# Joining the block-boundary edge sums to the block accumulators on the Vector engine instead of through the PE

A Trainium2 kernel in Tile, reviewed for correctness before it was run.

## The reference

~~~python
import numpy as np
import jax
import jax.numpy as jnp
def _softmax(x, axis=-1):
    return jax.nn.softmax(x, axis=axis)
def _gelu(x):
    return jax.nn.gelu(x, approximate=True)
def _silu(x):
    return jax.nn.silu(x)
def _sigmoid(x):
    return jax.nn.sigmoid(x)
def _layernorm(x, axis=-1, eps=1e-05):
    m = jnp.mean(x, axis=axis, keepdims=True)
    v = jnp.var(x, axis=axis, keepdims=True)
    return (x - m) / jnp.sqrt(v + eps)
def _scatter_add(tgt, idx, src, axis=0):
    return tgt.at[idx].add(src)
def _segment_sum(src, seg, n):
    return jax.ops.segment_sum(src, seg, n)
kernel_name = 'mk_gnn_preln_d1_gnn_r8_57709c'
def setup_inputs(seed: int=0):
    np.random.seed(seed)
    _w = jnp.asarray
    def _rec_inputs():
        import jax
        import jax.numpy as jnp
        _gk = jax.random.key(seed)
        x = -0.0003713 + 1 * jax.random.normal(jax.random.fold_in(_gk, 1), (12500, 128), jnp.float32)
        src = jax.random.randint(jax.random.fold_in(_gk, 2), (200000,), 0, 12500, jnp.int32)
        dst = jax.random.randint(jax.random.fold_in(_gk, 3), (200000,), 0, 12500, jnp.int32)
        _o = jnp.argsort(dst, stable=True)
        src = src[_o]
        dst = dst[_o]
        return (x, src, dst)
    x, src, dst = _rec_inputs()
    def _L0_gnn_setup():
        import jax, jax.numpy as jnp
        import numpy as np
        N, E, D, H = (12500, 75000, 128, 512)
        key = jax.random.key(seed)
        ks = jax.random.split(key, 9)
        s = 0.05
        return {'z': jax.random.normal(ks[0], (N, D), dtype=jnp.float32), 'edge_index': jax.random.randint(ks[1], (2, E), 0, N, dtype=jnp.int64), 'Wg': jax.random.normal(ks[2], (D, D), dtype=jnp.float32) * s, 'Ws': jax.random.normal(ks[3], (D, D), dtype=jnp.float32) * s, 'bg': jnp.zeros((D,), dtype=jnp.float32), 'W1': jax.random.normal(ks[4], (D, H), dtype=jnp.float32) * s, 'b1': jnp.zeros((H,), dtype=jnp.float32), 'W2': jax.random.normal(ks[5], (H, H), dtype=jnp.float32) * s, 'b2': jnp.zeros((H,), dtype=jnp.float32), 'W3': jax.random.normal(ks[6], (H, D), dtype=jnp.float32) * s, 'b3': jnp.zeros((D,), dtype=jnp.float32)}
    _L0_gnn_all = _L0_gnn_setup()
    _L0_gnn_in = {k: v for k, v in _L0_gnn_all.items() if k in ('Wg', 'Ws', 'bg', 'W1', 'b1', 'W2', 'b2', 'W3', 'b3')}
    del _L0_gnn_all
    return {'x': x, 'src': src, 'dst': dst, 'L0_gnn_Wg': _L0_gnn_in['Wg'], 'L0_gnn_Ws': _L0_gnn_in['Ws'], 'L0_gnn_bg': _L0_gnn_in['bg'], 'L0_gnn_W1': _L0_gnn_in['W1'], 'L0_gnn_b1': _L0_gnn_in['b1'], 'L0_gnn_W2': _L0_gnn_in['W2'], 'L0_gnn_b2': _L0_gnn_in['b2'], 'L0_gnn_W3': _L0_gnn_in['W3'], 'L0_gnn_b3': _L0_gnn_in['b3']}
def reference(x, src, dst, L0_gnn_Wg, L0_gnn_Ws, L0_gnn_bg, L0_gnn_W1, L0_gnn_b1, L0_gnn_W2, L0_gnn_b2, L0_gnn_W3, L0_gnn_b3):
    import jax
    import jax.numpy as jnp
    def _L0_gnn_ref(z, edge_index, Wg, Ws, bg, W1, b1, W2, b2, W3, b3):
        import jax, jax.numpy as jnp
        import numpy as np
        N, E, D, H = (12500, 75000, 128, 512)
        src, dst = (edge_index[0], edge_index[1])
        n = z.shape[0]
        msgs = z[src]
        agg = jax.ops.segment_sum(msgs, dst, num_segments=n)
        deg = jax.ops.segment_sum(jnp.ones((src.shape[0],), z.dtype), dst, num_segments=n)
        agg = agg / jnp.maximum(deg, 1.0)[:, None]
        h = jax.nn.relu(agg @ Wg + z @ Ws + bg)
        h = jnp.tanh(h @ W1 + b1)
        h = jnp.tanh(h @ W2 + b2)
        return h @ W3 + b3
    edge_index = jnp.stack([src, dst])
    h = jnp.maximum(_layernorm(x, axis=-1), 0.0)
    x = x + _L0_gnn_ref(h, edge_index, L0_gnn_Wg, L0_gnn_Ws, L0_gnn_bg, L0_gnn_W1, L0_gnn_b1, L0_gnn_W2, L0_gnn_b2, L0_gnn_W3, L0_gnn_b3)
    return x
_drawn_inputs = setup_inputs
def setup_inputs(seed=0):
    import zlib
    import numpy as np
    out = dict(_drawn_inputs(seed))
    spreads = {'L0_gnn_bg': (0.0, 0.1),
     'L0_gnn_b1': (0.0, 0.1),
     'L0_gnn_b2': (0.0, 0.1),
     'L0_gnn_b3': (0.0, 0.1)}
    factors = {}
    for name, (base, spread) in spreads.items():
        noise = np.random.default_rng([zlib.crc32(name.encode()), seed]).standard_normal(out[name].shape)
        drawn = base * np.exp(spread * noise) if base else spread * noise
        out[name] = jnp.asarray(drawn.astype(out[name].dtype))
    for name, factor in factors.items():
        out[name] = (out[name] * factor).astype(out[name].dtype)
    return out
~~~

## The kernel before

This version passed the check below.

Parts that the change does not touch are left out, as marked.

~~~python
from contextlib import ExitStack
import concourse.bass as bass
import concourse.tile as tile
from concourse import mybir
from concourse._compat import with_exitstack
F32 = mybir.dt.float32
BF16 = mybir.dt.bfloat16
I32 = mybir.dt.int32
U8 = mybir.dt.uint8
AF = mybir.ActivationFunctionType
ALU = mybir.AluOpType
AX = mybir.AxisListType
PSUM = bass.MemoryType.PSUM
P = 128
EPS = 1e-5
CPR = 16
BLK = 512
PIECE = 14
GRP = 8
NRAW = 10
RAW0 = 256
STEP = 40
AHEAD = 44
SLOW0 = 160
EACH = 72
TOGETHER = 4
LOADS = 32
LATE = 12
LEAD = 16
QUICK = 1312
WINDOWS = ((0, 144), (1496, 88), (1536, 56), (1552, 40))
W_RAW = 160
W_MAX = max(W_RAW, *(w for _, w in WINDOWS))
NCOPY = 4
GPIECE = 16
GAHEAD = 3
def windowed(ctx, tc, x, src, dst, Wg, Ws, bg, W1, b1, W2, b2, W3, b3, out, flag):
    nc = tc.nc
    N, D = x.shape
    (E,) = src.shape
    H = W1.shape[1]
    HM = H // P
    NT = -(-N // P)
    NP = NT * P
    ROW = CPR * P
    NROW = -(-E // ROW)
    FULL = E // ROW
    REST = E - FULL * ROW
    NCH = -(-E // P)
    LAST = E - (NCH - 1) * P
    NCOL = NROW * CPR
# ... lines 52 to 68 left out
    def window(c):
# ... lines 70 to 72 left out
        return per * c + first(w), w
    blocks, n = [], 0
    for w in [BLK] * (N // BLK - 1) + [BLK // 2] + [P] * 2 + [P - 16]:
        blocks.append((n, w))
        n += w
    blocks.append((n, N - n))
    assert 0 < N - n <= P
    dram = ctx.enter_context(tc.tile_pool(name="dram", bufs=1, space=bass.MemoryType.DRAM))
    const = ctx.enter_context(tc.tile_pool(name="const", bufs=1))
    raws = ctx.enter_context(tc.tile_pool(name="raws", bufs=1))
    rows_one = ctx.enter_context(tc.tile_pool(name="rows_one", bufs=4))
    rows_in = ctx.enter_context(tc.tile_pool(name="rows_in", bufs=AHEAD))
    ps_c = ctx.enter_context(tc.tile_pool(name="ps_c", bufs=1, space=PSUM))
    ps_a = ctx.enter_context(tc.tile_pool(name="ps_a", bufs=2, space=PSUM))
    ps_m = ctx.enter_context(tc.tile_pool(name="ps_m", bufs=3, space=PSUM))
    ps_b = ctx.enter_context(tc.tile_pool(name="ps_b", bufs=1, space=PSUM))
    ps_t = ctx.enter_context(tc.tile_pool(name="ps_t", bufs=1, space=PSUM))
    rsrc = const.tile([P, NRAW, GRP], I32, name="rsrc")
    rdst = const.tile([P, NRAW, GRP], I32, name="rdst")
# ... lines 92 to 95 left out
    jp = const.tile([P, P], I32, name="jp")
    nc.gpsimd.iota(jp, pattern=[[1, P]], base=0, channel_multiplier=-1)
    lane_i = const.tile([P, W_MAX], I32, name="lane_i")
    nc.gpsimd.iota(lane_i, pattern=[[1, W_MAX]], base=0, channel_multiplier=0)
    row_i = const.tile([P, NROW], I32, name="row_i")
    nc.gpsimd.iota(row_i, pattern=[[per * CPR, NROW]], base=0, channel_multiplier=0)
    q_i = const.tile([P, CPR], I32, name="q_i")
    nc.gpsimd.iota(q_i, pattern=[[per, CPR]], base=first(WINDOWS[0][1]), channel_multiplier=0)
    raw_rows = []
    for g in range(NRAW):
        t = raws.tile([P, GRP, D], F32, name=f"raw{g}")
# ... lines 107 to 112 left out
    ident = const.tile([P, P], F32, name="ident")
    nc.vector.tensor_scalar(ident, jp, 0.0, None, op0=ALU.is_equal)
    ones = const.tile([P, P], BF16, name="ones")
    nc.vector.memset(ones, 1.0)
    eps = const.tile([P, 1], F32, name="eps")
    nc.vector.memset(eps, EPS)
    shared = ps_c.tile([P, BLK], F32, name="shared")
# ... lines 120 to 123 left out
    htab = dram.tile([NP, D], F32, name="htab")
    scol = const.tile([P, NCOL], I32, name="scol")
    dloc = const.tile([P, NCOL], F32, name="dloc")
    def spread(f, k):
        return f[:, :, None].to_broadcast([P, k, D])
    def centre(pool, xt, k, stats, bufs=2):
        nc.vector.tensor_reduce(stats[:, 0], xt, AX.X, ALU.add)
        nc.vector.scalar_tensor_tensor(xt, spread(stats[:, 0], k), -1.0 / D, xt, op0=ALU.mult, op1=ALU.add)
        sq = pool.tile([P, k, D], F32, name=f"sq{k}", bufs=bufs)
        if bufs > 1:
            nc.scalar.activation(sq, xt, AF.Square)
        else:
            nc.vector.tensor_tensor(sq, xt, xt, op=ALU.mult)
        nc.vector.tensor_reduce(stats[:, 1], sq, AX.X, ALU.add)
    def factors(stats):
        nc.scalar.activation(stats[:, 1], stats[:, 1], AF.Sqrt, bias=eps, scale=1.0 / D)
        nc.vector.reciprocal(stats[:, 1], stats[:, 1])
    def scale(h, xt, k, stats):
        nc.vector.scalar_tensor_tensor(h, xt, 0.0, spread(stats[:, 1], k), op0=ALU.max, op1=ALU.mult)
    with tc.tile_pool(name="setup", bufs=1) as sp, tc.tile_pool(name="ln", bufs=2) as ln:
        def indices(name, a, pad, keep):
            r = sp.tile([NROW, ROW], I32, name="idx_raw")
# ... lines 146 to 151 left out
            rf = sp.tile([NROW, ROW], F32, name="idx_f")
            nc.vector.tensor_copy(rf, r)
            for q0 in range(0, CPR, 4):
                p = ps_m.tile([P, 4, P], F32, name="pm")
                for q in range(4):
                    nc.tensor.transpose(p[:, q, :NROW], rf[:, (q0 + q) * P : (q0 + q + 1) * P], ident[:NROW, :NROW])
                keep(q0, p[:, :, :NROW].rearrange("p q r -> p r q"))
        def by_row(t):
# ... lines 160 to 162 left out
        def keep_dst(q0, p):
            nc.vector.tensor_tensor(
                by_row(dloc)[:, :, q0 : q0 + 4], p, by_row(low)[:, :, q0 : q0 + 4], op=ALU.subtract
            )
        pieces = [(0, 4), (4, PIECE - 4)] + [(t, min(PIECE, NT - t)) for t in range(PIECE, NT, PIECE)]
        for i, (t0, k) in enumerate(pieces):
            xt = ln.tile([P, PIECE, D], F32, name="xt", bufs=3)
            whole = min(N - t0 * P, k * P) // P
            rest = min(N - t0 * P, k * P) - whole * P
            if rest:
                nc.vector.memset(xt[:, whole, :], 0.0)
# ... lines 174 to 178 left out
            stats = ps_a.tile([P, BLK], F32, name="agg")[:, : 2 * k].rearrange("p (s t) -> p s t", s=2)
# ... lines 180 to 182 left out
            h = ln.tile([P, PIECE, D], F32, name="h")
            scale(h[:, :k], xt, k, stats)
            nc.sync.dma_start(htab[t0 * P : (t0 + k) * P, :].rearrange("(t p) d -> p t d", p=P), h[:, :k])
        low = sp.tile([P, NCOL], F32, name="low")
        nc.vector.tensor_copy(row_f, row_i)
        nc.vector.tensor_tensor(
            by_row(low), row_f[:, :, None].to_broadcast([P, NROW, CPR]), q_i[:, None, :].to_broadcast([P, NROW, CPR]),
            op=ALU.add,
        )
        for c0, w in WINDOWS[1:]:
            v = low[:, c0:]
            nc.vector.tensor_scalar(v, v, float(first(w) - window(c0 - 1)[0] + per * (c0 - 1)), None, op0=ALU.add)
        indices("dst", dst, 2 * N, keep_dst)
        steps, at = (t[:, RAW0:RAW1].rearrange("p (u k) -> p u k", k=STEP) for t in (dloc, low))
        nc.vector.scalar_tensor_tensor(
            steps[:, :, :GRP], rdst, float(first(WINDOWS[0][1]) - first(W_RAW, per * GRP)),
            at[:, :, :1].to_broadcast([P, NRAW, GRP]), op0=ALU.add, op1=ALU.subtract,
        )
    wg = const.tile([P, D], F32, name="wg")
    nc.scalar.dma_start(wg, Wg)
    ws = const.tile([P, D], F32, name="ws")
    nc.scalar.dma_start(ws, Ws)
    w1 = const.tile([P, H], F32, name="w1")
    nc.scalar.dma_start(w1, W1)
    w2 = const.tile([P, HM, H], F32, name="w2")
    nc.scalar.dma_start(w2, W2.rearrange("(k p) f -> p k f", p=P))
    w3 = const.tile([P, HM, D], F32, name="w3")
    nc.scalar.dma_start(w3, W3.rearrange("(k p) f -> p k f", p=P))
    bgc = const.tile([P, 1], F32, name="bgc")
    nc.scalar.dma_start(bgc, bg.rearrange("(p o) -> p o", o=1))
    b1c = const.tile([P, HM], F32, name="b1c")
    b2c = const.tile([P, HM], F32, name="b2c")
# ... lines 215 to 217 left out
    b3c = const.tile([P, 1], F32, name="b3c")
    nc.scalar.dma_start(b3c, b3.rearrange("(p o) -> p o", o=1))
    total = const.tile([1, len(blocks)], F32, name="total")
    ed = ctx.enter_context(tc.tile_pool(name="ed", bufs=3))
    ml = ctx.enter_context(tc.tile_pool(name="ml", bufs=2))
    rows_t, ohs, acc = {}, {}, {}
    class pe:
        def matmul(*a, **k):
            tc.keep_in_program_order(nc.tensor.matmul(*a, **k))
# ... lines 227 to 232 left out
    def gather(c):
        r = rows_in.tile([P, D], F32, name="rows")
# ... lines 235 to 239 left out
    ROWB = 4 * D
    hbytes = htab.rearrange("n d -> (n d)").bitcast(U8)
    at_i = const.tile([len(slow), P], I32, name="at_i")
    for i, c in enumerate(slow):
        nc.scalar.dma_start(at_i[i : i + 1, :], src[c * P : (c + 1) * P].rearrange("(o p) -> o p", o=1))
    place = const.tile([len(slow), P], I32, name="place")
    nc.vector.tensor_scalar(place, at_i, float(ROWB), None, op0=ALU.mult)
    class act:
        def activation(*a, **k):
# ... lines 249 to 251 left out
    def row_loads():
        for i, c in enumerate(slow):
            r = rows_one.tile([P, D], F32, name="srows")
# ... lines 255 to 275 left out
    OHS = 4
    PITCH = WINDOWS[0][1] + per * (GRP - 1)
    oh_bufs = [const.tile([P, GRP, PITCH], F32, name=f"oh{i}") for i in range(OHS)]
# ... lines 279 to 282 left out
    def onehot(g):
        k = min(GRP, NCH - g * GRP)
        lo, w = window(g * GRP)
        is_raw = raw(g * GRP)
        oh = ed.tile([P, GRP, W_RAW], F32, name="ohr", bufs=2) if is_raw else oh_bufs[g % OHS]
        if not is_raw and w < oh_w[g % OHS]:
            nc.vector.memset(oh[:, :, w : oh_w[g % OHS]], 0.0)
            oh_w[g % OHS] = w
# ... lines 291 to 296 left out
        cnt = ed.tile([P, PITCH], BF16, name="cnt", bufs=2)
        part, row, col = oh.ap
        shifted = bass.AP(tensor=oh.tensor, offset=oh.offset, ap=[part, [col[0], n], [step * col[0], k]])
        with nc.allow_low_precision(reason="whole numbers up to the windows that reach a node"):
            nc.vector.tensor_reduce(cnt[:, :n], shifted, AX.X, ALU.add)
            for b, (n0, m) in enumerate(blocks):
                a0, a1 = max(lo, n0), min(lo + n, n0 + m)
                if a0 < a1:
                    if b not in counts:
                        counts[b] = ed.tile([P, BLK], BF16, name="deg", bufs=3) if m > P else ed.tile(
                            [P, P], BF16, name="deg_s", bufs=4
                        )
                        nc.vector.memset(counts[b][:, :m], 0.0)
                    d = counts[b][:, a0 - n0 : a1 - n0]
                    nc.vector.tensor_tensor(d, d, cnt[:, a0 - lo : a1 - lo], op=ALU.add)
    reach = [[] for _ in blocks]
    for c in range(NCH):
        lo, w = window(c)
        for b, (n, m) in enumerate(blocks):
            if lo < n + m and lo + w > n:
                reach[b].append(c)
    rds = {}
    def count(b):
        n, m = blocks[b]
        dg = flat(ps_m.tile([P, 4, P], F32, name="pm"))
        pe.matmul(dg[:, :m], ones, counts.pop(b)[:, :m], start=True, stop=True)
        rd = ml.tile([P, BLK], F32, name="rd", bufs=3)
        nc.vector.tensor_scalar(rd[:, :m], dg[:, :m], 1.0, None, op0=ALU.max)
        nc.vector.tensor_reduce(total[:, b : b + 1], dg[:1, :m], AX.X, ALU.add)
        nc.vector.reciprocal(rd[:, :m], rd[:, :m])
        rds[b] = rd
    across = [[c for c in reach[b] if c in reach[b + 1]] for b in range(len(blocks) - 1)] + [[]]
    inside = [[c for c in cs if c not in across[b] and (b == 0 or c not in across[b - 1])] for b, cs in enumerate(reach)]
    assert all(sum(c in cs for cs in across + inside) == 1 for c in range(NCH))
    edge = {}
    def edge_span(b):
        spans = [window(c) for c in across[b]]
        return min(lo for lo, _ in spans), max(lo + w for lo, w in spans)
    def add(c):
        rows, oh = rows_t.pop(c), ohs[c // GRP][:, c % GRP]
        lo, w = window(c)
        b = min(b for b, cs in enumerate(reach) if c in cs)
        n, m = blocks[b]
        if c in across[b]:
            e0, e1 = edge_span(b)
            if c == across[b][0]:
                edge[b] = ps_b.tile([P, BLK], F32, name="edge")
            pe.matmul(
                edge[b][:, lo - e0 : lo - e0 + w], rows, oh[:, :w], start=(c == across[b][0]),
                stop=(c == across[b][-1]), skip_group_check=True,
            )
            if c == across[b][-1]:
                sums = ed.tile([P, BLK], F32, name="sums", bufs=2)
                act.copy(sums[:, : e1 - e0], edge.pop(b)[:, : e1 - e0])
                edges[b] = sums
            return
        a0, a1 = max(lo, n), min(lo + w, n + m)
        if b not in acc:
            acc[b] = ps_a.tile([P, BLK], F32, name="agg")
            start = True
        else:
            start = False
        pe.matmul(
            acc[b][:, a0 - n : a1 - n], rows, oh[:, a0 - lo : a1 - lo], start=start,
            stop=(c == inside[b][-1] and not across[b]), skip_group_check=True,
        )
    edges = {}
    def merge(b):
        e0, e1 = edge_span(b)
        sums = edges.pop(b)
        for i in (b, b + 1):
            n, m = blocks[i]
            a0, a1 = max(e0, n), min(e1, n + m)
            new = i not in acc
            if new:
                acc[i] = ps_a.tile([P, BLK], F32, name="agg")
            pe.matmul(
                acc[i][:, a0 - n : a1 - n], ident, sums[:, a0 - e0 : a1 - e0], start=new, stop=(i == b),
                skip_group_check=True,
            )
    owns, hTs, xss, stores = {}, {}, {}, []
    def own(s):
        n0 = s * BLK
        n = min(BLK, N - n0)
        k = -(-n // P)
        hb = ml.tile([P, BLK // P, D], F32, name="hb", bufs=2)
        sp_dma(hb[:, :k], htab[n0 : n0 + k * P, :].rearrange("(t p) d -> p t d", p=P))
        owns[s] = hb
    def own_turned(s):
        k = -(-min(BLK, N - s * BLK) // P)
        hb = owns.pop(s)
        pt = ps_t.tile([P, BLK // P, P], F32, name="pt")
        for t in range(k):
            pe.transpose(pt[:, t, :], hb[:, t, :], ident)
        hT = ml.tile([P, BLK], F32, name="hT", bufs=3)
        act.copy(hT[:, : k * P], pt[:, :k, :].rearrange("p t n -> p (t n)"))
        hTs[s] = hT
    def own_part(b):
        n0, n = blocks[b]
        whole = n // P
        if n == BLK:
            xb = ml.tile([P, BLK // P, D], F32, name="xb")
        else:
            xb = ml.tile([P, -(-n // P), D], F32, name=f"xs{b}", bufs=1)
# ... lines 401 to 403 left out
            sp_dma(xb[: n - whole * P, whole, :], x[n0 + whole * P : n0 + n, :])
        xss[b] = xb
    mTs, h0s, h1s, h2s, h3s = {}, {}, {}, {}, {}
    def costs(b):
        n = blocks[b][1]
        return n, 4 * (n / 2400 + 0.003), 0.5 + n / 1200
    def wide(b):
        return (P, 2) if blocks[b][1] <= P else (BLK, 1)
    def mean(b):
        n, mm, hop = costs(b)
        yield 0, 0
        mTs[b] = ml.tile([P, BLK], F32, name="mT")
        nc.vector.tensor_tensor(mTs[b][:, :n], acc[b][:, :n], rds.pop(b)[:, :n], op=ALU.mult)
    def part0(b):
        n, mm, hop = costs(b)
        s, off = divmod(blocks[b][0], BLK)
        yield mm, 0
        p0 = flat(ps_m.tile([P, 4, P], F32, name="pm"))
        pe.matmul(p0[:, :n], ws, hTs[s][:, off : off + n], start=True, stop=False)
        yield mm, n / 90
        pe.matmul(p0[:, :n], wg, mTs.pop(b)[:, :n], start=False, stop=True)
        h0s[b] = ml.tile([P, BLK], F32, name="h0")
        act.activation(h0s[b][:, :n], p0[:, :n], AF.Relu, bias=bgc)
    def part1(b, spread):
        n, mm, hop = costs(b)
        size, bufs = wide(b)
        h0, h1s[b] = h0s.pop(b), ml.tile([P, HM, size], F32, name=f"h1_{size}", bufs=bufs)
        for m in range(HM):
            if spread and m > 1:
                yield 0, 0
            yield mm, hop if m == 0 else 0
            p1 = flat(ps_m.tile([P, 4, P], F32, name="pm"))
            pe.matmul(p1[:, :n], w1[:, m * P : (m + 1) * P], h0[:, :n], start=True, stop=True)
            act.activation(h1s[b][:, m, :n], p1[:, :n], AF.Tanh, bias=b1c[:, m : m + 1])
    def part2(b):
# ... lines 439 to 442 left out
        h1, h2s[b] = h1s.pop(b), ml.tile([P, HM, size], F32, name=f"h2_{size}", bufs=bufs)
        for m in range(HM):
            p2 = flat(ps_m.tile([P, 4, P], F32, name="pm"))
            for kk in range(HM):
                yield mm, hop if m == 0 and kk == HM - 1 else 0
                pe.matmul(
                    p2[:, :n], w2[:, kk, m * P : (m + 1) * P], h1[:, kk, :n], start=(kk == 0), stop=(kk == HM - 1)
                )
            act.activation(h2s[b][:, m, :n], p2[:, :n], AF.Tanh, bias=b2c[:, m : m + 1])
    def part3(b):
        n, mm, hop = costs(b)
        h2 = h2s.pop(b)
        p3 = flat(ps_m.tile([P, 4, P], F32, name="pm"))
        for kk in range(HM):
            yield mm, hop if kk == HM - 1 else 0
            pe.matmul(p3[:, :n], w3[:, kk, :], h2[:, kk, :n], start=(kk == 0), stop=(kk == HM - 1))
        h3s[b] = ml.tile([P, BLK], F32, name="h3", bufs=1)
        act.activation(h3s[b][:, :n], p3[:, :n], AF.Identity, bias=b3c)
    def part4(b):
        n0, (n, mm, hop) = blocks[b][0], costs(b)
        k, whole = -(-n // P), n // P
        rest = n - whole * P
        xb, h3 = xss.pop(b), h3s.pop(b)
        yield k * 0.225, hop
        po = ps_t.tile([P, BLK // P, P], F32, name="pt")
        for t in range(k):
            r = min(P, n - t * P)
            pe.transpose(po[:r, t, :], h3[:, t * P : t * P + r], ident)
        o = ml.tile([P, BLK // P, D], F32, name="o")
        if whole:
            nc.vector.tensor_tensor(o[:, :whole], po[:, :whole], xb[:, :whole], op=ALU.add)
            stores.append((at, out[n0 : n0 + whole * P, :].rearrange("(t p) d -> p t d", p=P), o[:, :whole, :]))
        if rest:
            nc.vector.tensor_tensor(o[:rest, whole], po[:rest, whole], xb[:rest, whole], op=ALU.add)
            stores.append((at, out[n0 + whole * P : n0 + n, :], o[:rest, whole, :]))
    def one_by_one(*parts):
        for part in parts:
            yield from part()
    def layers(b, prev, older):
        part = lambda f, *a: lambda: f(*a)
        of = lambda block, *parts: [] if block is None else [part(f, block) for f in parts]
        if reach[b][-1] + LEAD < QUICK:
            return one_by_one(
                part(mean, b), *of(older, part3), part(part0, b), *of(prev, part2), *of(older, part4),
                part(part1, b, True),
            )
        return one_by_one(
            *of(older, part3), *of(prev, part2), *of(older, part4), *of(prev, part3, part4),
            part(mean, b), part(part0, b), part(part1, b, False), *of(b, part2, part3, part4),
        )
    order = [c for c in range(NCH) if not raw(c) and c not in slow]
    loading = row_loads()
    work, done, nxt, behind = [], 0, 0, 0
    ngrp = -(-NCH // GRP)
    span = BLK // per
    now = at = 0
    def store(upto):
        while stores and stores[0][0] <= upto:
            sp_dma(*stores.pop(0)[1:])
    def soonest():
        two = work[: 2 if len(work) > 1 and work[1][3] < work[0][3] and work[0][4] else 1]
        return min(two, key=lambda w: max(w[2], now), default=None)
    def go_on(w):
        nonlocal now
        if w:
            now = max(now, w[2]) + w[1]
            w[1:4] = *next(w[0], (None, 0)), w[3] + 1
            w[2] += now
# ... lines 511 to 518 left out
    for c in range(NCH):
        g = c // GRP
        at = c
        store(c if c >= QUICK else c - LATE)
        if c % GRP == 0 and g + 2 < ngrp:
            onehot(g + 2)
            if raw((g + 2) * GRP):
                raw_scaled(((g + 2) * GRP - RAW0) // STEP)
            if 2 <= g < 2 + NRAW:
                centre(ed, raw_rows[g - 2], GRP, raw_stats(g - 2), bufs=1)
            if g == 2 + NRAW:
                factors(stats_raw)
        while c % GRP == GRP // 2 and counted < len(blocks) and reach[counted][-1] // GRP <= g + (c >= QUICK):
            count(counted)
            counted += 1
        while nxt < len(order) and nxt < behind + AHEAD:
            gather(order[nxt])
            nxt += 1
        if not raw(c) and c not in slow:
            behind += 1
            batch = behind * P // (EACH * TOGETHER)
            if behind > SLOW0 - 3 * EACH and batch > (behind - 1) * P // (EACH * TOGETHER):
                next(loading, 0)
        if c >= QUICK:
            there = 7.5 + 1.251 * (NRAW * GRP + order.index(c)) if c not in slow else 0
            while soonest() and max(now, soonest()[2]) < there:
                go_on(soonest())
            now = max(now, there) + 0.27
        add(c)
        lead = LEAD if c < QUICK else 2
        if done < len(blocks) and (c - lead if across[done] else c) >= reach[done][-1]:
            if across[done]:
                merge(done)
            quick = reach[done][-1] + LEAD >= QUICK
            prev, older = (i if i >= 0 and reach[i][-1] + LEAD < QUICK else None for i in (done - 1, done - 2))
            older = None if quick and prev is None else older
            work.append([layers(done, prev, older), 0, 0, 0, quick and blocks[done][1] <= P])
            done += 1
        if c % span == span // 2 and (c // span + 1) * BLK < N:
            own_turned(c // span + 1)
            if (c // span + 2) * BLK < N:
                own(c // span + 2)
        if c < QUICK:
            if c % 2 == 0:
                go_on(work[0] if work else None)
        if c == QUICK:
            for b, (_, n) in enumerate(blocks):
                if n < BLK:
                    own_part(b)
# ... lines 568 to 570 left out
    seen = const.tile([1, 1], F32, name="seen")
    nc.vector.tensor_reduce(seen, total, AX.X, ALU.add)
    nc.vector.tensor_scalar(flag, seen, float(E), None, op0=ALU.not_equal)
def general(ctx, tc, x, src, dst, Wg, Ws, bg, W1, b1, W2, b2, W3, b3, out):
    nc = tc.nc
    N, D = x.shape
    (E,) = src.shape
    H = W1.shape[1]
    HM = H // P
    assert D == P and H % P == 0
    NT = -(-N // P)
    NP = NT * P
    TAIL = N - (NT - 1) * P
    NR = NP + P
    ROW = CPR * P
    NROW = -(-E // ROW)
    FULL = E // ROW
    REST = E - FULL * ROW
    NGROUP = -(-E // (NCOPY * P))
    assert NROW <= P and NT <= P and TAIL < P and REST
    dram = ctx.enter_context(tc.tile_pool(name="g_dram", bufs=1, space=bass.MemoryType.DRAM))
    const = ctx.enter_context(tc.tile_pool(name="g_const", bufs=1))
    keep = ctx.enter_context(tc.tile_pool(name="g_keep", bufs=1))
    htab = dram.tile([NP, D], F32, name="htab")
    agg = [dram.tile([NR, D], F32, name=f"agg{j}") for j in range(NCOPY)]
    jp = const.tile([P, P], I32, name="jp")
    nc.gpsimd.iota(jp, pattern=[[1, P]], base=0, channel_multiplier=-1)
    ident = const.tile([P, P], F32, name="ident")
    nc.vector.tensor_scalar(ident, jp, 0.0, None, op0=ALU.is_equal)
    before = const.tile([P, P], F32, name="before")
    nc.vector.tensor_scalar(before, jp, 0.0, None, op0=ALU.is_lt)
    lane_i = const.tile([P, P], I32, name="lane_i")
    nc.gpsimd.iota(lane_i, pattern=[[1, P]], base=0, channel_multiplier=0)
    lane = const.tile([P, P], BF16, name="lane")
    nc.vector.tensor_copy(lane, lane_i)
    spare_i = const.tile([P, 1], I32, name="spare_i")
    nc.gpsimd.iota(spare_i, pattern=[[1, 1]], base=NP, channel_multiplier=1)
    spare = const.tile([P, 1], F32, name="spare")
    nc.vector.tensor_copy(spare, spare_i)
    eps = const.tile([P, 1], F32, name="eps")
    nc.vector.memset(eps, EPS)
    pieces = [(t, min(GPIECE, NT - t)) for t in range(0, NT, GPIECE)]
    xs = []
    for i, (t0, nt) in enumerate(pieces):
        xt = keep.tile([P, nt, D], F32, name=f"x{i}")
        rows = min(N - t0 * P, nt * P)
        whole = rows // P
        if rows < nt * P:
# ... lines 619 to 623 left out
    cols_pool = tc.tile_pool(name="g_cols", bufs=1)
    cols = cols_pool.__enter__()
    setup = tc.tile_pool(name="g_setup", bufs=1)
    sp = setup.__enter__()
    raw = {}
    for name, a, pad in (("src", src, 0), ("dst", dst, N)):
        r = sp.tile([NROW, ROW], I32, name=f"{name}_raw")
        nc.vector.memset(r, pad)
        even = FULL // 16 * 16
        for lo, hi in ((0, even), (even, FULL)):
            if hi > lo:
                nc.scalar.dma_start(r[lo:hi, :], a[lo * ROW : hi * ROW].rearrange("(p e) -> p e", e=ROW))
        nc.scalar.dma_start(r[FULL : FULL + 1, :REST], a[FULL * ROW : E].rearrange("(p e) -> p e", p=1))
        raw[name] = r
    wg = const.tile([P, D], F32, name="wg")
    nc.scalar.dma_start(wg, Wg)
    ws = const.tile([P, D], F32, name="ws")
    nc.scalar.dma_start(ws, Ws)
    w1 = const.tile([P, H], F32, name="w1")
    nc.scalar.dma_start(w1, W1)
    w2 = const.tile([P, HM, H], F32, name="w2")
    nc.scalar.dma_start(w2, W2.rearrange("(k p) f -> p k f", p=P))
    w3 = const.tile([P, HM, D], F32, name="w3")
    nc.scalar.dma_start(w3, W3.rearrange("(k p) f -> p k f", p=P))
    bgc = const.tile([P, 1], F32, name="bgc")
    nc.scalar.dma_start(bgc, bg.rearrange("(p o) -> p o", o=1))
    b1c = const.tile([P, HM], F32, name="b1c")
    b2c = const.tile([P, HM], F32, name="b2c")
# ... lines 652 to 654 left out
    b3r = const.tile([P, D], F32, name="b3r")
    nc.scalar.dma_start(b3r, bass.AP(tensor=b3.tensor, offset=b3.offset, ap=[[0, P], [1, D]]))
    ZC = NR * D // P // 9
    zero = sp.tile([P, ZC], F32, name="zero")
    nc.gpsimd.memset(zero, 0.0)
    for j in range(NCOPY):
        flat = agg[j].rearrange("(p r) d -> p (r d)", p=P)
        nc.sync.dma_start(
            flat.rearrange("p (i c) -> p i c", c=ZC), zero[:, None, :].to_broadcast([P, 9, ZC])
        )
    NCOL = NROW * CPR
    dcol = cols.tile([P, NROW, CPR], F32, name="dcol")
    scol = cols.tile([P, NROW, CPR], I32, name="scol")
    ps_tr = tc.tile_pool(name="g_ps_tr", bufs=2, space=PSUM)
    pst = ps_tr.__enter__()
    for name, col in (("src", scol), ("dst", dcol)):
        rf = sp.tile([NROW, ROW], F32, name=f"{name}_f", tag="rf")
        nc.vector.tensor_copy(rf, raw[name])
        for q0 in range(0, CPR, 4):
            p = pst.tile([P, 4, P], F32, name="tr")
            for q in range(4):
                nc.tensor.transpose(p[:, q, :NROW], rf[:, (q0 + q) * P : (q0 + q + 1) * P], ident[:NROW, :NROW])
            nc.vector.tensor_copy(col[:, :, q0 : q0 + 4], p[:, :, :NROW].rearrange("p q r -> p r q"))
    dcol = dcol.rearrange("p r q -> p (r q)")
    scol = scol.rearrange("p r q -> p (r q)")
    to_spare = cols.tile([P, NCOL], F32, name="to_spare")
    nc.vector.tensor_scalar(to_spare, dcol, -1.0, spare, op0=ALU.mult, op1=ALU.add)
    dint = sp.tile([P, NCOL], I32, name="dint")
    nc.vector.tensor_copy(dint, dcol)
    part = sp.tile([P, NCOL], I32, name="part")
    nc.vector.tensor_scalar(part, dint, P - 1, None, op0=ALU.bitwise_and)
    dlow = cols.tile([P, NCOL], BF16, name="dlow")
    nc.vector.tensor_copy(dlow, part)
    part2 = sp.tile([P, NCOL], I32, name="part2", tag="part")
    nc.vector.tensor_scalar(part2, dint, 7, None, op0=ALU.logical_shift_right)
    dhigh = cols.tile([P, NCOL], BF16, name="dhigh")
    nc.vector.tensor_copy(dhigh, part2)
    hT = []
    with tc.tile_pool(name="g_ln", bufs=2) as ln:
        for i, (t0, nt) in enumerate(pieces):
            st = ln.tile([P, GPIECE, 6], F32, name="st")
            mv = ln.tile([P, GPIECE, 2], F32, name="mv")
# ... lines 697 to 699 left out
            rstd = ln.tile([P, GPIECE], F32, name="rstd")
            shift = ln.tile([P, GPIECE], F32, name="shift")
            nc.scalar.activation(rstd[:, :nt], mv[:, :nt, 1], AF.Sqrt, bias=eps)
            nc.vector.reciprocal(rstd[:, :nt], rstd[:, :nt])
            nc.vector.scalar_tensor_tensor(
                shift[:, :nt], mv[:, :nt, 0], -1.0, rstd[:, :nt], op0=ALU.mult, op1=ALU.mult
            )
            h = ln.tile([P, GPIECE, D], F32, name="h")
# ... lines 708 to 712 left out
            ht = keep.tile([P, nt * P], F32, name=f"hT{i}")
            for a in range(0, nt, 4):
                k = min(4, nt - a)
                p = pst.tile([P, 4, P], F32, name="tr")
                for t in range(k):
                    nc.tensor.transpose(p[:, t, :], h[:, a + t, :], ident)
                nc.vector.tensor_copy(ht[:, a * P : (a + k) * P], p[:, :k, :].rearrange("p t n -> p (t n)"))
            hT.append(ht)
            nc.vector.tensor_tensor(
                xs[i], xs[i], b3r[:, None, :].to_broadcast([P, nt, D]), op=ALU.add
            )
    ps_tr.__exit__(None, None, None)
    setup.__exit__(None, None, None)
    rdeg = keep.tile([P, NT], F32, name="rdeg")
    G = NCOPY
    with (
        tc.tile_pool(name="g_ed", bufs=2) as ed,
        tc.tile_pool(name="g_ed_in", bufs=GAHEAD + 1) as ed_in,
        tc.tile_pool(name="g_ps_b", bufs=2, space=PSUM) as ps_b,
        tc.tile_pool(name="g_ps_s", bufs=2, space=PSUM) as ps_s,
        tc.tile_pool(name="g_ps_d", bufs=1, space=PSUM) as ps_d,
    ):
        deg = ps_d.tile([P, NT], F32, name="deg")
        def gather(g):
            rows = ed_in.tile([P, G, D], F32, name="rows")
# ... lines 738 to 744 left out
        def add(g, rows):
            cs = slice(g * G, (g + 1) * G)
            across = ps_b.tile([P, G, P], F32, name="across")
            for j in range(G):
                c = g * G + j
                nc.tensor.transpose(across[:, j, :], dcol[:, c : c + 1].to_broadcast([P, P]), ident)
            same = ed.tile([P, G, P], F32, name="same")
            nc.vector.tensor_tensor(
                same, across, dcol[:, cs][:, :, None].to_broadcast([P, G, P]), op=ALU.is_equal
            )
            dup = ed.tile([P, G, P], F32, name="dup")
            nc.vector.tensor_tensor(dup, same, before[:, None, :].to_broadcast([P, G, P]), op=ALU.mult)
            cnt = ed.tile([P, G], F32, name="cnt")
            nc.vector.tensor_reduce(cnt, dup, AX.X, ALU.add)
            off = ed.tile([P, G], F32, name="off")
            nc.vector.scalar_tensor_tensor(off, cnt, 0.0, to_spare[:, cs], op0=ALU.is_gt, op1=ALU.mult)
            idx = ed.tile([P, G], I32, name="idx", bufs=4)
            nc.vector.tensor_tensor(idx, off, dcol[:, cs], op=ALU.add)
            sums = ps_s.tile([P, G, D], F32, name="sums")
            for j in range(G):
                nc.tensor.matmul(sums[:, j, :], same[:, j, :], rows[:, j, :], start=True, stop=True)
            sums_sb = ed.tile([P, G, D], F32, name="sums_sb", bufs=4)
            nc.scalar.copy(sums_sb, sums)
            for j in range(G):
                nc.gpsimd.indirect_dma_start(
                    out=agg[j], out_offset=bass.IndirectOffsetOnAxis(ap=idx[:, j : j + 1], axis=0),
                    in_=sums_sb[:, j, :], in_offset=None, compute_op=ALU.add,
                )
            low = ed.tile([P, G, P], BF16, name="low")
# ... lines 774 to 777 left out
            high = ed.tile([P, G, NT], BF16, name="high")
# ... lines 779 to 782 left out
            for j in range(G):
                nc.tensor.matmul(
                    deg, low[:, j, :], high[:, j, :],
                    start=(g == 0 and j == 0), stop=(g == NGROUP - 1 and j == G - 1),
                )
        ahead = [gather(g) for g in range(min(GAHEAD, NGROUP))]
        for g in range(NGROUP):
            if g + GAHEAD < NGROUP:
                ahead.append(gather(g + GAHEAD))
            add(g, ahead.pop(0))
        nc.vector.tensor_scalar(rdeg, deg, 1.0, None, op0=ALU.max)
        nc.vector.reciprocal(rdeg, rdeg)
    cols_pool.__exit__(None, None, None)
    with (
        tc.tile_pool(name="g_ml_in", bufs=3) as ml_in,
        tc.tile_pool(name="g_ml", bufs=2) as ml,
        tc.tile_pool(name="g_ps_t", bufs=2, space=PSUM) as ps_t,
        tc.tile_pool(name="g_ps_m", bufs=4, space=PSUM) as ps_m,
        tc.tile_pool(name="g_ps_o", bufs=2, space=PSUM) as ps_o,
    ):
        for t0 in range(0, NT, 4):
            k = min(4, NT - t0)
            n = k * P
            i, a = divmod(t0, GPIECE)
            parts = ml_in.tile([P, NCOPY, 4, D], F32, name="parts")
            for j in range(NCOPY):
                q = nc.sync if j % 2 == 0 else nc.scalar
                q.dma_start(
                    parts[:, j, :k, :], agg[j][t0 * P : (t0 + k) * P, :].rearrange("(t p) d -> p t d", p=P)
                )
            mean = ml.tile([P, 4, D], F32, name="mean")
            nc.vector.tensor_tensor(mean[:, :k], parts[:, 0, :k], parts[:, 1, :k], op=ALU.add)
            other = ml.tile([P, 4, D], F32, name="other")
            nc.vector.tensor_tensor(other[:, :k], parts[:, 2, :k], parts[:, 3, :k], op=ALU.add)
            nc.vector.tensor_tensor(mean[:, :k], mean[:, :k], other[:, :k], op=ALU.add)
            nc.vector.tensor_tensor(
                mean[:, :k], mean[:, :k], rdeg[:, t0 : t0 + k][:, :, None].to_broadcast([P, k, D]), op=ALU.mult
            )
            pt = ps_t.tile([P, 4, P], F32, name="pt")
            for t in range(k):
                nc.tensor.transpose(pt[:, t, :], mean[:, t, :], ident)
            mT = ml.tile([P, 4 * P], F32, name="mT")
            nc.vector.tensor_copy(mT[:, :n], pt[:, :k, :].rearrange("p t n -> p (t n)"))
            p0 = ps_m.tile([P, 4 * P], F32, name="pm")
            nc.tensor.matmul(p0[:, :n], ws, hT[i][:, a * P : a * P + n], start=True, stop=False)
            nc.tensor.matmul(p0[:, :n], wg, mT[:, :n], start=False, stop=True)
            h0 = ml.tile([P, 4 * P], F32, name="h0")
            nc.scalar.activation(h0[:, :n], p0[:, :n], AF.Relu, bias=bgc)
            h1 = ml.tile([P, HM, 4 * P], F32, name="h1")
            for m in range(HM):
                p1 = ps_m.tile([P, 4 * P], F32, name="pm")
                nc.tensor.matmul(p1[:, :n], w1[:, m * P : (m + 1) * P], h0[:, :n], start=True, stop=True)
                nc.scalar.activation(h1[:, m, :n], p1[:, :n], AF.Tanh, bias=b1c[:, m : m + 1])
            h2 = ml.tile([P, HM, 4 * P], F32, name="h2")
            for m in range(HM):
                p2 = ps_m.tile([P, 4 * P], F32, name="pm")
# ... lines 839 to 844 left out
            po = ps_o.tile([P, 4, D], F32, name="po")
# ... lines 846 to 851 left out
            o = ml.tile([P, 4, D], F32, name="o")
# ... lines 853 to 860 left out
def gnn_kernel(ctx: ExitStack, tc: tile.TileContext, *args):
    nc = tc.nc
    keep = ctx.enter_context(tc.tile_pool(name="flags", bufs=1))
    flag = keep.tile([1, 1], I32, name="flag")
# ... lines 865 to 870 left out
_INS = [
# ... lines 872 to 874 left out
_OUTS = [((12500, 128), "float32")]
def kernel(**inputs):
# ... lines 877 to 883 left out
    for name in _INS:
        a = _np.ascontiguousarray(inputs[name])
        arrays[f"in_{name}_dram"] = a
        args.append(nc.dram_tensor(f"in_{name}_dram", a.shape, _mybir.dt.from_np(a.dtype), kind="ExternalInput").ap())
    for i, (shape, dtype) in enumerate(_OUTS):
        dt = _mybir.dt.from_np(_np.dtype(dtype))
        args.append(nc.dram_tensor(f"out_{i}_dram", shape, dt, kind="ExternalOutput").ap())
# ... lines 891 to 896 left out
~~~

## The change

Chunks whose window straddles two node blocks are summed in a separate PSUM tile and copied to SBUF as `sums`. Previously `merge` pushed those sums back into both accumulators with identity matmuls. The new `merged` removes that PE work: when the mean is formed, the Vector engine adds the saved boundary sums to the accumulator over the boundary ranges and multiplies by the reciprocal degree, while the middle is multiplied directly. `sums` shrinks to 288 columns and gets four buffers, because each one now lives until both neighbouring blocks have formed their means.

~~~diff
--- before.py
+++ after.py
@@ -345,9 +345,9 @@
                 edge[b][:, lo - e0 : lo - e0 + w], rows, oh[:, :w], start=(c == across[b][0]),
                 stop=(c == across[b][-1]), skip_group_check=True,
             )
             if c == across[b][-1]:
-                sums = ed.tile([P, BLK], F32, name="sums", bufs=2)
+                sums = ed.tile([P, 288], F32, name="sums", bufs=4)
                 act.copy(sums[:, : e1 - e0], edge.pop(b)[:, : e1 - e0])
                 edges[b] = sums
             return
         a0, a1 = max(lo, n), min(lo + w, n + m)
@@ -357,24 +357,25 @@
         else:
             start = False
         pe.matmul(
             acc[b][:, a0 - n : a1 - n], rows, oh[:, a0 - lo : a1 - lo], start=start,
-            stop=(c == inside[b][-1] and not across[b]), skip_group_check=True,
+            stop=(c == inside[b][-1]), skip_group_check=True,
         )
     edges = {}
-    def merge(b):
-        e0, e1 = edge_span(b)
-        sums = edges.pop(b)
-        for i in (b, b + 1):
-            n, m = blocks[i]
-            a0, a1 = max(e0, n), min(e1, n + m)
-            new = i not in acc
-            if new:
-                acc[i] = ps_a.tile([P, BLK], F32, name="agg")
-            pe.matmul(
-                acc[i][:, a0 - n : a1 - n], ident, sums[:, a0 - e0 : a1 - e0], start=new, stop=(i == b),
-                skip_group_check=True,
-            )
+    def merged(b, mT):
+        n, m = blocks[b]
+        rd = rds.pop(b)
+        a = 0
+        ends = [(max(lo, n) - n, min(hi, n + m) - n, e) for e in (b - 1, b) if e >= 0 and across[e] for lo, hi in [edge_span(e)]]
+        for a0, a1, e in ends:
+            k = n + a0 - edge_span(e)[0]
+            nc.vector.tensor_tensor(mT[:, a0:a1], acc[b][:, a0:a1], edges[e][:, k : k + a1 - a0], op=ALU.add)
+            nc.vector.tensor_tensor(mT[:, a0:a1], mT[:, a0:a1], rd[:, a0:a1], op=ALU.mult)
+            if a0 > a:
+                nc.vector.tensor_tensor(mT[:, a:a0], acc[b][:, a:a0], rd[:, a:a0], op=ALU.mult)
+            a = a1
+        if a < m:
+            nc.vector.tensor_tensor(mT[:, a:m], acc[b][:, a:m], rd[:, a:m], op=ALU.mult)
     owns, hTs, xss, stores = {}, {}, {}, []
     def own(s):
         n0 = s * BLK
         n = min(BLK, N - n0)
@@ -412,9 +413,9 @@
     def mean(b):
         n, mm, hop = costs(b)
         yield 0, 0
         mTs[b] = ml.tile([P, BLK], F32, name="mT")
-        nc.vector.tensor_tensor(mTs[b][:, :n], acc[b][:, :n], rds.pop(b)[:, :n], op=ALU.mult)
+        merged(b, mTs[b])
     def part0(b):
         n, mm, hop = costs(b)
         s, off = divmod(blocks[b][0], BLK)
         yield mm, 0
@@ -546,10 +547,8 @@
             now = max(now, there) + 0.27
         add(c)
         lead = LEAD if c < QUICK else 2
         if done < len(blocks) and (c - lead if across[done] else c) >= reach[done][-1]:
-            if across[done]:
-                merge(done)
             quick = reach[done][-1] + LEAD >= QUICK
             prev, older = (i if i >= 0 and reach[i][-1] + LEAD < QUICK else None for i in (done - 1, done - 2))
             older = None if quick and prev is None else older
             work.append([layers(done, prev, older), 0, 0, 0, quick and blocks[done][1] <= P])
~~~

## The check

The check is the build for the chip, then a run in the instruction-level simulator with its race detector on. The run must end, and the outputs must be finite and agree with the reference within bounds. The ways it can end:

A. it passes
B. a data race: two accesses to the same memory (SBUF, PSUM or DRAM) that nothing orders, a PSUM bank conflict among them
C. a semaphore race: a wait that different increments can meet, or an increment or clear that is not ordered with a wait and can change what the wait sees
D. deadlock or hang: instructions wait on each other for ever, whether the build finds the cycle, the simulator stops, or the run times out
E. NaN or inf turns up in an output or on the way
F. wrong values: finite, but they differ from the reference by more than the check allows
G. a read of memory that was never written or still holds another tile's data, or an access out of bounds
H. the build refuses the kernel: no space, an operand or instruction that the hardware rules do not allow, or a check of the builder such as low-precision accumulation
I. the chip stops the program with an error

## The review, before the run

**Geometry.** E/N gives `per` = 8, `NCH` = 1563 and 28 blocks: 23 of 512, then 256, 128, 128, 112 and 100. `first` is not shown. Its second argument in `first(W_RAW, per * GRP)` suggests the centred form (span − w)/2, giving −68, −40, −24 and −16 for the four widths.

**Least trusted: coverage of `acc[b]`.** After the change only inside chunks write the accumulator. The deleted identity matmuls also wrote every boundary column, overwriting where the written-bit was clear.

`merged` reads `acc[b][:, a0:a1]` over the whole boundary range. For w = 144 the windows are 8c−68 to 8c+76, so both ends are 4 mod 8, while the block edges are multiples of 8.
- Block 0: the last inside chunk is c = 54, ending at 508. Chunk 55 ends at 516 and goes to `edge`. Columns 508..511 of `acc[0]` get no matmul.
- Block 1: the first inside chunk is c = 73, starting at 516. Columns 0..3 get none.
- Most 512-wide blocks repeat this at both ends. No raw group helps the first blocks, since raw chunks begin at 256.

The `agg` slots were used earlier only for `stats`, at most 28 columns. So 508..511 were never written, and columns 0..3 can hold bytes of an older `stats` or accumulator tile. `start=True` clears bits, not data, as the Trainium skill's PSUM page says.

The first `tensor_tensor(mT, acc, edges, add)` therefore reads unwritten PSUM. Only a `first` rounded to multiples of 8 for every width avoids this; plain −w/2 moves the gap to the 88-wide windows.

**Second doubt: overlapping ends.** In block 24, edge 23 reaches 12112 (column 80) and edge 24 begins at 12080 (column 48). The second add overwrites columns 48..79 without `edges[23]`. Block 25 has the same 48..80 overlap. Loss needs a chunk to sit about 8 nodes above its expectation, under two standard deviations there, so the data may hide it. Block 23 overlaps at 116..140, but about seven deviations out. Blocks 26 and 27 do not overlap.

**Checked and found safe.**
- `sums` width: the widest span is 280 (372..652 around 512), and 220 for edge 23. Raw windows at boundaries stay inside these, so 288 holds.
- `sums` slots: edge b is last read by `mean(b + 1)`. Edge b+4 is copied about three 512-blocks later. At the tail, `sums[26]` at c = 1551 needs `mean(23)`, queued at c = 1510. Four buffers suffice.
- `ps_a`: `acc` was already created by `add` before `merge` ran, and is still released by `mean`. No new slot cycle appears; the PE has less to wait for.
- `stop=(c == inside[b][-1])`: adds run in chunk order, so that is the last write to the accumulator. Chunks 1496..1498, inside after across chunk 1495, are included.
- Availability: `mean(b)` is queued only after `reach[b][-1]`, which is `across[b][-1]`, so `edges[b]` exists. `rds.pop(b)` happens once.
- Ordering: Tile tracks PE to DVE on `acc`, ACT to DVE on `sums`, and the in-place `mT` operations.
- Operands: each new instruction has at most one PSUM input, and the `k` index shift is right.
- SBUF: `sums` grows from 4096 to 4608 bytes per partition. A rough total is near 204 KiB against about 208, tight but plausible.
- Numerics: fp32 adds replace fp32 identity matmuls.

The uncovered columns in block 0 come up at the first mean, before the overlap matters. The result is either a refused read of unwritten PSUM or NaN on the way.

Chances: A 13%, B 2%, C 1%, D 3%, E 25%, F 8%, G 45%, H 3%, I 0%.
Forecast: G

## The result

The version read memory that it had not written, or went out of bounds.

~~~text
RuntimeError: Attempt to read data for psum tensor agg_807 (id: 19) accessed memory that's partially uninitialized
~~~

## The repair

A later version passed the same check. Against the failing version:

~~~diff
--- before.py
+++ after.py
@@ -358,29 +358,35 @@
             start = False
         pe.matmul(
             acc[b][:, a0 - n : a1 - n], rows, oh[:, a0 - lo : a1 - lo], start=start,
             stop=(c == inside[b][-1]), skip_group_check=True,
         )
     edges = {}
     def merged(b, mT):
         n, m = blocks[b]
         rd = rds.pop(b)
-        a = 0
-        ends = [(max(lo, n) - n, min(hi, n + m) - n, e) for e in (b - 1, b) if e >= 0 and across[e] for lo, hi in [edge_span(e)]]
-        for a0, a1, e in ends:
-            k = n + a0 - edge_span(e)[0]
-            nc.vector.tensor_tensor(mT[:, a0:a1], acc[b][:, a0:a1], edges[e][:, k : k + a1 - a0], op=ALU.add)
-            nc.vector.tensor_tensor(mT[:, a0:a1], mT[:, a0:a1], rd[:, a0:a1], op=ALU.mult)
-            if a0 > a:
-                nc.vector.tensor_tensor(mT[:, a:a0], acc[b][:, a:a0], rd[:, a:a0], op=ALU.mult)
-            a = a1
-        if a < m:
-            nc.vector.tensor_tensor(mT[:, a:m], acc[b][:, a:m], rd[:, a:m], op=ALU.mult)
+        parts = []
+        if inside[b]:
+            spans = [window(c) for c in inside[b]]
+            parts.append((max(min(lo for lo, _ in spans), n), min(max(lo + w for lo, w in spans), n + m), acc[b], n))
+        for e in (b - 1, b):
+            if e >= 0 and across[e]:
+                e0, e1 = edge_span(e)
+                parts.append((max(e0, n), min(e1, n + m), edges[e], e0))
+        cuts = sorted({a for a0, a1, _, _ in parts for a in (a0, a1)})
+        for a0, a1 in zip(cuts, cuts[1:]):
+            over = [t[:, a0 - o : a1 - o] for p0, p1, t, o in parts if p0 <= a0 and a1 <= p1]
+            out = mT[:, a0 - n : a1 - n]
+            s = over[0]
+            for t in over[1:]:
+                nc.vector.tensor_tensor(out, s, t, op=ALU.add)
+                s = out
+            nc.vector.tensor_tensor(out, s, rd[:, a0 - n : a1 - n], op=ALU.mult)
     owns, hTs, xss, stores = {}, {}, {}, []
     def own(s):
         n0 = s * BLK
         n = min(BLK, N - n0)
         k = -(-n // P)
         hb = ml.tile([P, BLK // P, D], F32, name="hb", bufs=2)
         sp_dma(hb[:, :k], htab[n0 : n0 + k * P, :].rearrange("(t p) d -> p t d", p=P))
         owns[s] = hb
     def own_turned(s):
~~~

## Why

**The fault.** `merged` reads the block accumulator over columns that no matmul writes any more:

`nc.vector.tensor_tensor(mT[:, a0:a1], acc[b][:, a0:a1], edges[e][:, k : k + a1 - a0], op=ALU.add)`

Here `a0:a1` is the whole part of `edge_span(e)` that lies in block b. The accumulator itself is now written only by the inside branch of `add`. A chunk whose window straddles two blocks goes to `edge[b]` instead and never touches `acc[b]`.

Before the change, `merge` ran an identity matmul over exactly `a0:a1` in both neighbouring blocks. Besides adding the boundary sums, it gave a value to every boundary column that inside chunks had missed. With `start=False` such a column is overwritten where its written-bit is clear. Removing the matmul removed that write, while the read kept its old range.

**The arithmetic.** A window starts at `per * c + first(w)`, with `per` equal to 8. The definition of `first` is left out; the centred form, −68 for the 144-wide windows, is inferred. With it, block 0 goes as follows:
- Chunk 54 is the last inside chunk and ends at 432 + 76 = 508.
- Chunk 55 ends at 516, so it crosses 512 and goes to the edge tile. It starts at 372, so `a0:a1` is 372:512.
- Columns 372..507 are written and 508..511 are not.

In block 1 the first inside chunk is 73, starting at 516, so columns 0..3 have no writer. A read of such a mixed range fits "partially uninitialized" on a tensor named `agg_…`. The `stats` tiles carry the same name, but their code is unchanged and passed before.

**The repair.** Two things in it remove the fault. The accumulator enters `parts` only over the hull of the inside windows, `max(min(lo for lo, _ in spans), n)` to `min(max(lo + w for lo, w in spans), n + m)`. The `cuts` loop then reads a tile only on pieces its part covers, so the outermost boundary columns come from `edges` alone.

This is a cure and does not merely silence the check. No inside chunk reaches those columns, so the inside contribution is zero and the edge sum is the whole sum. It relies on the hull having no hole; the passing run supports that.

The guard `if inside[b]:` covers a block with no inside chunk. By the inferred geometry the blocks checked have one, so it is not needed for this message.

The repair also changes something else. Its loop `for t in over[1:]:` adds every part that covers a piece. The failing version wrote each end separately, so where two spans overlap, the second write dropped the first edge. By the inferred geometry that happens in block 24 at columns 48..79. This did not cause the message, and whether it would have exceeded the bounds is not run.

The 288-column `sums` with four buffers and the new `stop` condition survive the repair unchanged, so they are not the cause.

**Not settled.** The message does not say which block `agg_807` belongs to, nor which columns were missing. The exact gap depends on the left-out `first`.

## On a chip

Yes, it would do harm: the add would take whatever the bank held at those columns into the means of nodes next to block ends, giving wrong values with no error unless the leftovers happened to be zero. This rests on the code and on the Trainium skill's PSUM page, which says that nothing resets PSUM data between executes within a process and that `first_mm` clears bits and not data; no chip run is shown.

## The review in hindsight

The forecast was right, and so was the cause. The deciding step was to ask who still writes each column of `acc[b]` once `merge` is gone: "The deleted identity matmuls also wrote every boundary column, overwriting where the written-bit was clear." It then set the last inside window's end, 508, against the read range up to 512.

The review said that `first` was not shown and named a form that would close the gap in blocks 0 and 1, which is the right way to lean on a left-out line. Its claim that this form avoids the fault leaves out the raw groups: with their windows inferred as one per group and centred, the group at chunk 456 starts at 3600 while block 7 starts at 3584 and chunk 455 crosses 3584, so columns 0..15 of block 7 would have no inside writer even with the rounding. It divided its weight between a refused read and NaN, and the tool refused the read.

Its second doubt, the overlapping ends, is not shown by the run, but the repair rewrites that code so that overlapping edges are summed.

## What to carry to other kernels

When an accumulating matmul is replaced by an add on another engine, list which columns that matmul was the only one to write, because a matmul with a clear written-bit also initialises. Compare the union of the remaining writers' ranges with the range of every read, with real window ends and not only with block sizes. When a result is built from several partial sums with different ranges, cut it at every range end and, on each piece, add exactly the parts that cover it; check that each part is written throughout its range and that no needed piece is left without a part.
